# A change to a kernel

A Trainium2 kernel in raw Bass. Each change is traced through the code before it is run; then its result is given, and at the end why.

## The inputs

The reference program's inputs, by name, type and shape:

~~~text
L0_attn_x: float32 [1, 2048, 128]
L0_attn_Wq: float32 [128, 1024]
L0_attn_bq: float32 [1024]
L0_attn_Wk: float32 [128, 1024]
L0_attn_bk: float32 [1024]
L0_attn_Wv: float32 [128, 1024]
L0_attn_bv: float32 [1024]
L0_attn_Wo: float32 [1024, 128]
L0_attn_bo: float32 [128]
L0_ffn_gate_w: float32 [128, 8]
L0_ffn_w1: float32 [8, 128, 512]
L0_ffn_b1: float32 [8, 512]
L0_ffn_w2: float32 [8, 512, 128]
L0_ffn_b2: float32 [8, 128]
~~~

## The kernel

This version passes the check below. Parts that the changes do not touch are left out, as marked.

~~~python
import math
from contextlib import ExitStack
import numpy as np
import concourse.bass as bass
from concourse import mybir
ALU = mybir.AluOpType
ACT = mybir.ActivationFunctionType
AX = mybir.AxisListType
F32 = mybir.dt.float32
F32R = mybir.dt.float32r
U32 = mybir.dt.uint32
I32 = mybir.dt.int32
P = 128
T, D = 2048, 128
H, DH = 16, 64
HD = H * DH
E, F = 8, 512
EPS = 1e-5
DEN_MIN = 1e-6
NC = T // P
SC = 4
NS = NC // SC
ST = SC * P
NP = H // 2
VW = DH + 1
CS = 2 * VW
GH = 4
NG = H // GH
FB = F // P
QK_JOBS = 2 * NP
V_JOBS = 2 * SC
K_JOBS = 2 * SC
GROUPS = SC * NG
PH = 2 * GH
PAIRS = GROUPS // 2
V_AT = {2 * _m + 2: _m for _m in range(V_JOBS - 1)}
K_ORDER = ((0, 0), (1, 0), (2, 0), (0, 1), (1, 1), (2, 1), (3, 0), (3, 1))
K_AT = {6: 0, 8: 1, 10: 2, 11: 3, 12: 4, 14: 5, 15: 6}
COMB_AT, BIAS_AT, BIAS_AFTER = 7, 9, 4
OT_AT, WO_AT, YT_AT, GATE_AT = 3, 5, 11, 14
STATS_AFTER, NORM_AFTER, NORMED_AFTER, YLOW_AFTER, BEST_AFTER = 1, 2, 3, 5, 6
TB = P
UNITS = tuple((i, range(SC)) for i in range(NS - 1)) + ((NS - 1, range(2)), (NS - 1, range(2, SC)))
NU = len(UNITS)
def full_after(tokens):
    return -(-(2 * tokens - E * (TB - 1)) // TB)
TABLES = (2, 4)
FIRST = (0, full_after(T - SC * P))
NB = (2 * T + E * (TB - 1)) // TB
COUNT = (FIRST[1], NB - FIRST[1])
PITCH = 2 * T
PLACES = E * PITCH - T
ROW = D + 2
QC = E * T // TB
BR = T // P
SPREAD = ((0, 4), (4, 8))
ONE_Q, FULL_Q, START_Q, E_Q, AT_Q = 48, 56, 57, 58, 59
YR, ZR, WR, XR = 10, 8, 6, 4
def moe_block(nc, x, Wq, bq, Wk, bk, Wv, bv, Wo, bo, gate_w, w1, b1, w2, b2,
              c_rot, c_pair, c_ident, c_small, c_tri, c_ids, out, ybuf, zbuf):
    with ExitStack() as ctx:
        def sb(name, shape, dt=F32):
            return ctx.enter_context(nc.sbuf_tensor(name, shape, dt))
        def sem(name):
            return ctx.enter_context(nc.semaphore(name))
        ps = ctx.enter_context(nc.psum_tensor("ps", [P, 8, 512], F32))
        x_sb = sb("x_sb", [P, NC, D])
        wo_sb = sb("wo_sb", [P, NP, D])
        gate_sb = sb("gate_sb", [P, E])
        gate_hi = sb("gate_hi", [P, E], F32R)
        gate_lo = sb("gate_lo", [P, E], F32R)
        brows = sb("brows", [2 * NP, P])
        bcols = sb("bcols", [P, 2 * NP])
        b1q = sb("b1q", [QC, F])
        bv_all = sb("bv_all", [P, HD])
        bo_all = sb("bo_all", [P, D])
        b2_sb = sb("b2_sb", [P, D])
        rot = sb("rot", [P, 4, NC])
        pair = sb("pair", [P, SC, P])
        ident = sb("ident", [P, P])
        small = sb("small", [P, 64])
        iota = small[:, 0:E]
        tri = sb("tri", [P, 2, P], F32R)
        ids = sb("ids", [P, 2, NC], U32)
        blank = sb("blank", [P, BR, ROW])
        neg_half = sb("neg_half", [P, NC])
        mv = sb("mv", [P, NC, 2])
        st6 = sb("st6", [P, NC, 6])
        rstd = sb("rstd", [P, NC])
        veps = sb("veps", [P, NC])
        xh = sb("xh", [P, SC, D])
        xT_hi = sb("xT_hi", [P, ST], F32R)
        xT_lo = sb("xT_lo", [P, ST], F32R)
        cs4 = sb("cs4", [P, 4, SC])
        am = sb("am", [P, 2, 2, PH // 2, P])
        state = sb("state", [P, NP, CS])
        tcs = sb("tcs", [P, 2, H, VW])
        rden = sb("rden", [P, 2, H])
        dmax = sb("dmax", [P, 2, H])
        on = sb("on", [P, 2, H, DH])
        oT = sb("oT", [P, 2, NP, P])
        mv2 = sb("mv2", [P, SC, 2])
        st62 = sb("st62", [P, SC, 6])
        rstd2 = sb("rstd2", [P, SC])
        veps2 = sb("veps2", [P, SC])
        yr = sb("yr", [P, 2, SC, ROW])
        yT_hi = sb("yT_hi", [P, ST], F32R)
        yT_lo = sb("yT_lo", [P, ST], F32R)
        lg = sb("lg", [P, SC, E])
        top = sb("top", [P, SC, E])
        idx = sb("idx", [P, SC, E], U32)
        idxf = sb("idxf", [P, SC, 2])
        warm = sb("warm", [P, 1])
        holder = sb("holder", [P, 1])
        gap = sb("gap", [P, SC])
        th = sb("th", [P, SC])
        hot = sb("hot", [P, 2, SC, E])
        hotw = sb("hotw", [P, 2, SC, E])
        any2 = sb("any2", [P, SC, E], F32R)
        cnt = sb("cnt", [P, E])
        pos = sb("pos", [P, SC, E])
        sel = sb("sel", [P, 2, SC, E])
        slot = sb("slot", [P, 2, SC], U32)
        nq8 = sb("nq8", [QC, E])
        nq = sb("nq", [QC, 1])
        ex = [sb(f"ex{k}", [QC, 2], F32R) for k in range(len(TABLES))]
        free = sb("free", [QC, 2])
        early = sb("early", [QC, 2])
        match = sb("match", [QC, NB])
        b1t = sb("b1t", [P, FB, NB])
        tab = sb("tab", [1, 2, NB], I32)
        comb = sb("comb", [P, SC, E])
        combT = sb("combT", [P, SC, P])
        yb = [sb(f"yb{k}", [P, ROW]) for k in range(3)]
        w1b = [sb(f"w1b{k}", [P, F]) for k in range(2)]
        xb = sb("xb", [P, XR, P])
        acc = x_sb
        attn = ExitStack()
        def sb_attn(name, shape, dt=F32):
            return attn.enter_context(nc.sbuf_tensor(name, shape, dt))
        W = sb_attn("W", [P, 6, HD], F32R)
        w_hi = [W[:, 2 * k, :] for k in range(3)]
        w_lo = [W[:, 2 * k + 1, :] for k in range(3)]
        qT = sb_attn("qT", [P, NP, ST])
        kT = sb_attn("kT", [P, NP, ST])
        kn = sb_attn("kn", [P, SC, HD])
        w_in = [kn[:, k, :] for k in (3, 1, 2)]
        os = sb_attn("os", [P, 2, 2, 2 * CS])
        vb = os[:].rearrange("p a r n -> p (a r n)")[:, 0:HD].rearrange("p (a n) -> p a n", a=2)
        vcs = sb_attn("vcs", [P, SC, H, 2, VW])
        attn.close()
        w2_sb = sb("w2_sb", [P, E, F])
        w1b += [sb(f"w1b{k}", [P, F]) for k in range(2, WR)]
        zin = sb("zin", [P, 2, NC, D])
        hT = sb("hT", [P, 2, FB, P])
        yb += [sb(f"yb{k}", [P, ROW]) for k in range(3, YR)]
        z = sb("z", [P, ZR, D])
        x_in = [sem(f"x_in{k}") for k in range(NS)]
        pair_in = [sem(f"pair_in{c}") for c in range(SC)]
        wl_in = [sem(f"wl_in{k}") for k in range(3)]
        w1_in = [sem(f"w1_in{k}") for k in range(WR)]
        w2_in = sem("w2_in")
        b1_in = sem("b1_in")
        yb_in = [sem(f"yb_in{k}") for k in range(YR)]
        z_out = [sem(f"z_out{k}") for k in range(ZR)]
        zin_in = [sem(f"zin_in{k}") for k in range(NS)]
        tri_in = sem("tri_in")
        blank_out = sem("blank_out")
        y_out = [sem(f"y_out{k}") for k in range(NU)]
        brow_in = sem("brow_in")
        row_in = sem("row_in")
        c_in = sem("c_in")
        stored = sem("stored")
        memsets = sem("memsets")
        bT_ps = sem("bT_ps")
        bT_ok = sem("bT_ok")
        whi_ok = sem("whi_ok")
        wlo_ok = sem("wlo_ok")
        bn1_ok = sem("bn1_ok")
        mv1_ok = sem("mv1_ok")
        var1 = sem("var1")
        rstd1_ok = sem("rstd1_ok")
        xh_ok = sem("xh_ok")
        xT_ps = sem("xT_ps")
        xThi_ok = sem("xThi_ok")
        xTlo_ok = sem("xTlo_ok")
        big_ps = sem("big_ps")
        big_ok = sem("big_ok")
        v_ps = sem("v_ps")
        v_add = sem("v_add")
        v_rot = sem("v_rot")
        kn_ps = sem("kn_ps")
        kn_ok = sem("kn_ok")
        cs_ok = sem("cs_ok")
        vone = sem("vone")
        sc_ps = sem("sc_ps")
        am_ok = sem("am_ok")
        o_ps = sem("o_ps")
        os_ok = sem("os_ok")
        tcs_ok = sem("tcs_ok")
        st_ok = sem("st_ok")
        dmax_ok = sem("dmax_ok")
        rden_ok = sem("rden_ok")
        on_ok = sem("on_ok")
        oT_ps = sem("oT_ps")
        oT_ok = sem("oT_ok")
        wo_ps = sem("wo_ps")
        x2_open = sem("x2_open")
        x2_ok = sem("x2_ok")
        bn2_ok = sem("bn2_ok")
        mv2_ok = sem("mv2_ok")
        var2 = sem("var2")
        rstd2_ok = sem("rstd2_ok")
        yh_ok = sem("yh_ok")
        yT_ps = sem("yT_ps")
        yThi_ok = sem("yThi_ok")
        yTlo_ok = sem("yTlo_ok")
        lg_ps = sem("lg_ps")
        lg_ok = sem("lg_ok")
        top_ok = sem("top_ok")
        gap_ok = sem("gap_ok")
        th_ok = sem("th_ok")
        idx_ok = sem("idx_ok")
        idxf_ok = sem("idxf_ok")
        wts_ok = sem("wts_ok")
        hot_ok = sem("hot_ok")
        hotw_ok = sem("hotw_ok")
        any_ok = sem("any_ok")
        comb_ok = sem("comb_ok")
        cT_ps = sem("cT_ps")
        cT_ok = sem("cT_ok")
        b2_ps = sem("b2_ps")
        acc0_ok = sem("acc0_ok")
        tri_ok = sem("tri_ok")
        rows_ok = sem("rows_ok")
        rank_ps = sem("rank_ps")
        sel_ok = sem("sel_ok")
        pos_ok = sem("pos_ok")
        cnt_ok = sem("cnt_ok")
        slot_ok = sem("slot_ok")
        nq8_ok = sem("nq8_ok")
        nq_ok = sem("nq_ok")
        ex_ok = sem("ex_ok")
        early_ok = sem("early_ok")
        free_ok = sem("free_ok")
        pre_ps = sem("pre_ps")
        match_ok = sem("match_ok")
        tab_ps = sem("tab_ps")
        tab_ok = sem("tab_ok")
        xb_ps = sem("xb_ps")
        xb_ok = sem("xb_ok")
        h_ps = sem("h_ps")
        h_ok = sem("h_ok")
# ... lines 254 to 283 left out
            def pair_in_next(i, c):
                sp.wait_ge(am_ok, i * PAIRS + (c + 1) * 2)
                sp.dma_start(pair[:, c, :], c_pair[:, (i + 1) * SC + c, :]).then_inc(pair_in[c], 16)
            def blank_next(e):
                sp.dma_start(ybuf[e * PITCH:e * PITCH + T, :].rearrange("(p s) w -> p (s w)", p=P),
                             blank[:].rearrange("p s w -> p (s w)")).then_inc(blank_out, 16)
# ... lines 290 to 311 left out
            def load_block(b):
                if b >= YR:
                    sp.wait_ge(z_out[(b - YR) % ZR], 16 * ((b - YR) // ZR + 1))
                at = sp.value_load(tab[0:1, 1, b:b + 1], min_val=0, max_val=PLACES)
                sp.dma_start(yb[b % YR][:], ybuf[bass.ds(at, TB), :]).then_inc(yb_in[b % YR], 16)
                if b >= WR:
                    sp.wait_ge(h_ps, 2 * (b - WR) + 2)
                sp.dma_start(w1b[b % WR][:], w1[bass.ds(at // PITCH, 1), :, :].rearrange("e p n -> p (e n)")
                             ).then_inc(w1_in[b % WR], 16)
            def unit_landed(u):
                sp.wait_ge(y_out[u], 16 * 2 * len(UNITS[u][1]))
# ... lines 323 to 344 left out
        def _(pool):
# ... lines 346 to 349 left out
            def first_root(k):
                pool.wait_ge(var1, k + 1)
                pool.tensor_tensor(rstd[:, k * SC:(k + 1) * SC], veps[:, k * SC:(k + 1) * SC],
                                   neg_half[:, 0:SC], ALU.pow).then_inc(rstd1_ok, 1)
# ... lines 354 to 360 left out
            def normalise(i, c):
                pool.wait_ge(rden_ok, i * SC + c + 1)
                if c >= 2:
                    pool.wait_ge(oT_ps, i * 2 * SC + 2 * (c - 1))
                pool.tensor_tensor(on[:, c % 2, :, :], tcs[:, c % 2, :, 0:DH],
                                   rden[:, c % 2, :, None].broadcast_to([P, H, DH]), ALU.mult
                                   ).then_inc(on_ok, 1)
            def open_residual(i):
                pool.wait_ge(xh_ok, (i + 1) * SC)
                tile = x_sb[:, i * SC:(i + 1) * SC, :]
                pool.tensor_tensor(tile, tile, bo_all[:, None, :].broadcast_to([P, SC, D]), ALU.add).then_inc(x2_open, 1)
            def root(u):
                n = len(UNITS[u][1])
                pool.wait_ge(var2, u + 1)
                pool.tensor_tensor(rstd2[:, 0:n], veps2[:, 0:n], neg_half[:, 0:n], ALU.pow).then_inc(rstd2_ok, 1)
            def second_rows(u):
                i, cs = UNITS[u]
                here = slice(cs[0], cs[-1] + 1)
                if 1 <= u <= NS - 1:
                    pool.wait_ge(y_out[u - 1], 16 * 2 * SC)
                pool.tensor_copy(yr[:, :, here, D].bitcast(U32), ids[:, :, i * SC + cs[0]:i * SC + cs[-1] + 1])
                pool.wait_ge(yh_ok, u + 1)
                pool.tensor_copy(yr[:, 1, here, 0:D], yr[:, 0, here, 0:D]).then_inc(rows_ok, 1)
            def rows_out(u, m):
                cs = UNITS[u][1]
                if m == 0:
                    pool.wait_ge(rows_ok, u + 1)
                    pool.wait_ge(slot_ok, u + 1)
                    pool.wait_ge(wts_ok, u + 1)
                    if u == 0:
                        pool.wait_ge(blank_out, 16 * (E + 1))
                k, c = m // len(cs), cs[m % len(cs)]
                pool.indirect_dma_start(ybuf, bass.IndirectOffsetOnAxis(ap=slot[:, k, c:c + 1], axis=0),
                                        yr[:, k, c, :], None).then_inc(y_out[u], 16)
            def attention(i):
                if i >= 1:
                    root(i - 1)
                    second_rows(i - 1)
                for c in range(SC):
                    if i >= 1 and c < 2:
                        pool.wait_ge(oT_ps, (i - 1) * 2 * SC + 2 * (c + SC - 1))
                    if i == 0 and c == 1:
                        pool.wait_ge(tri_ok, 1)
                    if c == 0:
                        if i == 0:
                            pool.wait_ge(c_in, 16 * 4)
                        open_residual(i)
                    normalise(i, c)
                    if i == NS - 1 and c == 2:
                        root(NS - 1)
                    if i >= 1 and c < len(SPREAD):
                        for m in range(*SPREAD[c]):
                            rows_out(i - 1, m)
            def results_out(b):
                pool.wait_ge(z_ok, b + 1)
                pool.indirect_dma_start(zbuf, bass.IndirectOffsetOnAxis(ap=yb[b % YR][:, D:D + 1].bitcast(U32), axis=0),
                                        z[:, b % ZR, :], None, bounds_check=2 * T - 1, oob_is_err=False).then_inc(z_out[b % ZR], 16)
# ... lines 418 to 447 left out
            def turn_out(i, c):
                for half in range(2):
                    act.wait_ge(oT_ps, i * 2 * SC + 2 * c + half + 1)
                    act.activation(oT[:, c % 2, half * 4:half * 4 + 4, :],
                                   ps[:, 6 + half, :].rearrange("p (a b) -> p a b", b=P), ACT.Copy
                                   ).then_inc(oT_ok, 1)
            def front(i, tail):
                def keys(m):
                    act.wait_ge(kn_ps, i * K_JOBS + m + 1)
                    c, half = K_ORDER[m]
                    act.activation(kn[:, c, half * 512:half * 512 + 512], ps[:, 5, :], ACT.Copy).then_inc(kn_ok, 1)
                for j in range(QK_JOBS):
                    if j in K_AT:
                        keys(K_AT[j])
                    dst = (kT if j < NP else qT)[:, j % NP, :]
                    col = (NP if j < NP else 0) + j % NP
                    act.wait_ge(big_ps, i * QK_JOBS + j + 1)
                    act.activation(dst, ps[:, j % 4, :], ACT.Relu, bias=bcols[:, col:col + 1]).then_inc(big_ok, 1)
                    if tail and j == OT_AT:
                        turn_out(i - 1, SC - 1)
                    if tail and j == YT_AT:
                        y_turned(i - 1, 6)
                    if i >= 2 and j == COMB_AT:
                        comb_turned(i - 2)
                keys(K_JOBS - 1)
            def y_turned(u, bank):
                n = len(UNITS[u][1]) * P
                act.wait_ge(yT_ps, u + 1)
                act.activation(yT_hi[:, 0:n], ps[:, bank, 0:n], ACT.Copy).then_inc(yThi_ok, 1)
            def share(u):
                cs = UNITS[u][1]
                act.wait_ge(gap_ok, u + 1)
                act.activation(th[:, cs[0]:cs[-1] + 1], gap[:, cs[0]:cs[-1] + 1], ACT.Tanh, scale=0.5).then_inc(th_ok, 1)
            def x_turned(i):
                act.wait_ge(xT_ps, i + 1)
                act.activation(xT_hi[:], ps[:, 6, :], ACT.Copy).then_inc(xThi_ok, 1)
            def comb_turned(i):
                act.wait_ge(cT_ps, i + 1)
                if i >= 1:
                    act.wait_ge(b2_ps, i)
                act.wait_ge(memsets, 4)
                act.activation(combT[0:E, :, :], ps[0:E, 7, :].rearrange("p (a b) -> p a b", b=P), ACT.Copy).then_inc(cT_ok, 1)
            def out_sums(i, n):
                act.wait_ge(o_ps, i * GROUPS + n + 1)
                if n == 0:
                    act.wait_ge(v_rot, i * V_JOBS + V_JOBS)
                if n >= 2:
                    act.wait_ge(tcs_ok, i * GROUPS + n - 1)
                act.activation(os[:, n % 2, :, 0:CS], ps[:, 2 + 2 * (n % 2):4 + 2 * (n % 2), CS:2 * CS],
                               ACT.Copy).then_inc(os_ok, 1)
            def attention(i, tail):
                for n in range(GROUPS - 2):
                    c, g = n // NG, n % NG
                    if g == 2 and c >= 1:
                        turn_out(i, c - 1)
                    out_sums(i, n)
                    if tail and n == 1:
                        share(i - 1)
                    if i == 0 and n == 1:
                        act.wait_ge(tri_in, 16 * 2)
                        act.activation(tri[:].rearrange("p s (h d) -> p (s h) d", d=DH), on[:, 1, 0:4, :], ACT.Copy
                                       ).then_inc(tri_ok, 1)
                    if n == GROUPS - 5 and i + 1 < NS:
                        x_turned(i + 1)
                turn_out(i, SC - 2)
            def last_pair(i):
                out_sums(i, GROUPS - 2)
                out_sums(i, GROUPS - 1)
# ... lines 516 to 521 left out
            def hidden(b):
                if b == 0:
                    act.wait_ge(tab_ok, 1)
                if b == FIRST[1]:
                    act.wait_ge(tab_ok, 2)
                if b >= 2:
                    act.wait_ge(z_ps, b - 1)
                for f in range(FB):
                    if f % 2 == 0:
                        act.wait_ge(h_ps, b * 2 + f // 2 + 1)
                    act.activation(hT[:, b % 2, f, :], ps[:, b % 2 * 2 + f // 2, f % 2 * P:f % 2 * P + P], ACT.Gelu,
                                   bias=b1t[:, f, b:b + 1]).then_inc(h_ok, 1)
# ... lines 534 to 559 left out
        def _(dve):
            def norm1_stats(k):
                dve.wait_ge(x_in[k], 16)
                for c in range(k * SC, (k + 1) * SC):
                    last = dve.bn_stats(st6[:, c, :], x_sb[:, c, :])
                last.then_inc(bn1_ok, 1)
                dve.wait_ge(bn1_ok, k + 1)
                for c in range(k * SC, (k + 1) * SC):
                    last = dve.bn_aggr(mv[:, c, :], st6[:, c, :])
                last.then_inc(mv1_ok, 1)
                dve.wait_ge(mv1_ok, k + 1)
                dve.tensor_scalar(veps[:, k * SC:(k + 1) * SC], mv[:, k * SC:(k + 1) * SC, 1], EPS, None, ALU.add
                                  ).then_inc(var1, 1)
            def normed(i):
                for c in range(SC):
                    dve.tensor_scalar(xh[:, c, :], x_sb[:, i * SC + c, :],
                                      mv[:, i * SC + c, 0:1], rstd[:, i * SC + c:i * SC + c + 1],
                                      ALU.subtract, ALU.mult).then_inc(xh_ok, 1)
            def low_half(k, count):
                dve.wait_ge(whi_ok, count)
                dve.tensor_tensor(w_lo[k][:], w_in[k], f32(w_hi[k][:]), ALU.subtract).then_inc(wlo_ok, 1)
            def angles(i):
                dve.tensor_copy(cs4[:], rot[:, :, i * SC:(i + 1) * SC]).then_inc(cs_ok, 1)
            def x_low(i):
                dve.wait_ge(xThi_ok, i + 1)
                dve.tensor_tensor(xT_lo[:], ps[:, 6, :], f32(xT_hi[:]), ALU.subtract).then_inc(xTlo_ok, 1)
            def ones_columns(i):
                dve.wait_ge(cs_ok, i + 1)
                for c in range(SC):
                    for s in range(2):
                        last = dve.tensor_copy(vcs[:, c, :, s, DH], cs4[:, s, c:c + 1].broadcast_to([P, H]))
                last.then_inc(vone, 1)
# ... lines 592 to 605 left out
            def front(i, tail):
                angles(i)
                ones_columns(i)
                for m in range(V_JOBS):
                    if m == V_JOBS - 1:
                        if not tail:
                            dve.wait_ge(c_in, 16 * 4)
                        masked(i, 0)
                    if not tail and 4 <= m < NS + 3:
                        norm1_stats(m - 3)
                    values(i, m, tail)
                    if not tail and m == 0:
                        low_half(0, 3)
                        dve.wait_ge(whi_ok, 4)
                        dve.tensor_tensor(gate_lo[:], gate_sb[:], f32(gate_hi[:]), ALU.subtract).then_inc(wlo_ok, 1)
                    if tail and m == STATS_AFTER:
                        norm2_stats(i - 1)
                    if tail and m == NORM_AFTER:
                        norm2(i - 1)
                    if tail and m == NORMED_AFTER:
                        normed2(i - 1)
                    if i >= 2 and m == BIAS_AFTER:
                        open_sum(i - 2)
                    if tail and m == YLOW_AFTER:
                        y_low(i - 1)
                    if tail and m == BEST_AFTER:
                        best_two(i - 1)
            def masked(i, p):
                c = p // 2
                if p % 2 == 0:
                    dve.wait_ge(pair_in[c], i * 16 + 16)
                dve.wait_ge(sc_ps, i * PAIRS + p + 1)
                if p >= 2:
                    dve.wait_ge(o_ps, i * GROUPS + 2 * p - 2)
                dve.tensor_tensor(am[:, p % 2, :, :, :],
                                  ps[:, 0:2, :].rearrange("p r (q t) -> p r q t", t=P),
                                  pair[:, c, None, None, :].broadcast_to([P, 2, PH // 2, P]), ALU.mult).then_inc(am_ok, 1)
            def taken(i, n, opening=False):
                c, g = n // NG, n % NG
                if g == 0 and c >= 2:
                    dve.wait_ge(on_ok, i * SC + c - 1)
                dve.wait_ge(os_ok, i * GROUPS + n + 1)
                ob = ps[:, 2 + 2 * (n % 2):4 + 2 * (n % 2), 0:CS]
                dve.tensor_tensor(state[:, 2 * g:2 * g + 2, :], ps[:, 2 + 2 * (n % 2):4 + 2 * (n % 2), 2 * CS:3 * CS],
                                  state[:, 2 * g:2 * g + 2, :], ALU.add).then_inc(st_ok, 1)
                taker = tcs[:, c % 2, g * GH:(g + 1) * GH, :].rearrange("p (r b) v -> p r (b v)", r=2)
                if opening:
                    dve.tensor_copy(taker, ob).then_inc(tcs_ok, 1)
                else:
                    dve.scalar_tensor_tensor(out=taker, in0=os[:, n % 2, :, 0:CS], scalar=cs4[:, 2, c:c + 1],
                                             in1=ob, op0=ALU.mult, op1=ALU.add).then_inc(tcs_ok, 1)
                if g == NG - 1:
                    dve.wait_ge(tcs_ok, i * GROUPS + n + 1)
                    dve.tensor_scalar(dmax[:, c % 2, :], tcs[:, c % 2, :, DH], cs4[:, 3, c:c + 1], None, ALU.max
                                      ).then_inc(dmax_ok, 1)
                    dve.wait_ge(dmax_ok, i * SC + c + 1)
                    dve.reciprocal(rden[:, c % 2, :], dmax[:, c % 2, :]).then_inc(rden_ok, 1)
            def residual(i, c, count=1):
                dve.wait_ge(wo_ps, i * SC + c + count)
                tile = acc[:, i * SC + c:i * SC + c + count, :]
                dve.tensor_tensor(tile, ps[:, 7, 0:count * D].rearrange("p (c d) -> p c d", d=D), tile, ALU.add
                                  ).then_inc(x2_ok, count)
            def norm2_stats(u):
                i, cs = UNITS[u]
                if cs[-1] == SC - 1:
                    residual(i, SC - 1)
                dve.wait_ge(x2_ok, i * SC + cs[-1] + 1)
                dve.memset(holder[:], 0.0)
                for m, c in enumerate(cs):
                    last = dve.bn_stats(st62[:, m, :], acc[:, i * SC + c, :])
                last.then_inc(bn2_ok, 1)
            def norm2(u):
                n = len(UNITS[u][1])
                dve.wait_ge(bn2_ok, u + 1)
                dve.memset(holder[:], 0.0)
                for m in range(n):
                    last = dve.bn_aggr(mv2[:, m, :], st62[:, m, :])
                last.then_inc(mv2_ok, 1)
                dve.wait_ge(mv2_ok, u + 1)
                dve.tensor_scalar(veps2[:, 0:n], mv2[:, 0:n, 1], EPS, None, ALU.add).then_inc(var2, 1)
            def normed2(u):
                i, cs = UNITS[u]
                dve.wait_ge(rstd2_ok, u + 1)
                if 1 <= u <= NS - 1:
                    dve.wait_ge(y_out[u - 1], 16 * 2 * SC)
                for m, c in enumerate(cs):
                    last = dve.tensor_scalar(yr[:, 0, c, 0:D], acc[:, i * SC + c, :], mv2[:, m, 0:1], rstd2[:, m:m + 1],
                                             ALU.subtract, ALU.mult)
                last.then_inc(yh_ok, 1)
            def y_low(u, bank=6):
                n = len(UNITS[u][1]) * P
                dve.wait_ge(yThi_ok, u + 1)
                dve.tensor_tensor(yT_lo[:, 0:n], ps[:, bank, 0:n], f32(yT_hi[:, 0:n]), ALU.subtract).then_inc(yTlo_ok, 1)
            def best_two(u, bank=7):
                cs = UNITS[u][1]
                n, here = len(cs), slice(cs[0], cs[-1] + 1)
                dve.wait_ge(lg_ps, u + 1)
                dve.tensor_copy(lg[:, here, :], ps[:, bank, 0:n * E].rearrange("p (c e) -> p c e", e=E)).then_inc(lg_ok, 1)
                dve.wait_ge(lg_ok, u + 1)
                dve.memset(holder[:], 0.0)
                for c in cs:
                    last = dve.max(top[:, c, :], lg[:, c, :])
                last.then_inc(top_ok, 1)
                dve.wait_ge(top_ok, u + 1)
                dve.tensor_tensor(gap[:, here], top[:, here, 0], top[:, here, 1], ALU.subtract).then_inc(gap_ok, 1)
                for c in cs:
                    last = dve.max_index(idx[:, c, :], top[:, c, :], lg[:, c, :])
                last.then_inc(idx_ok, 1)
                dve.wait_ge(idx_ok, u + 1)
                dve.tensor_copy(idxf[:, here, :], idx[:, here, 0:2]).then_inc(idxf_ok, 1)
                each = [P, 2, n, E]
                dve.wait_ge(idxf_ok, u + 1)
                if u >= 1:
                    dve.wait_ge(rank_ps, u)
                dve.tensor_tensor(hot[:, :, here, :], iota[:, None, None, :].broadcast_to(each),
                                  idxf[:, here, :].rearrange("p c k -> p k c")[:, :, :, None].broadcast_to(each),
                                  ALU.is_equal).then_inc(hot_ok, 1)
                dve.wait_ge(hot_ok, u + 1)
                dve.tensor_tensor(any2[:, here, :], hot[:, 0, here, :], hot[:, 1, here, :], ALU.add).then_inc(any_ok, 1)
            def shares(u):
                cs = UNITS[u][1]
                here = slice(cs[0], cs[-1] + 1)
                wts = yr[:, :, here, D + 1]
                dve.wait_ge(th_ok, u + 1)
                dve.tensor_scalar(wts[:, 0, :], th[:, here], 0.5, 0.5, ALU.mult, ALU.add)
                dve.tensor_scalar(wts[:, 1, :], th[:, here], -0.5, 0.5, ALU.mult, ALU.add).then_inc(wts_ok, 1)
            def combine(i):
                dve.wait_ge(wts_ok, i + 1 if i < NS - 1 else NU)
                if i >= 1:
                    dve.wait_ge(cT_ps, i)
                dve.tensor_tensor(hotw[:], hot[:], yr[:, :, :, D + 1][:, :, :, None].broadcast_to([P, 2, SC, E]), ALU.mult
                                  ).then_inc(hotw_ok, 1)
                dve.wait_ge(hotw_ok, i + 1)
                dve.tensor_tensor(comb[:], hotw[:, 0, :, :], hotw[:, 1, :, :], ALU.add).then_inc(comb_ok, 1)
            def places(u, bank=6):
                cs = UNITS[u][1]
                n, here = len(cs), slice(cs[0], cs[-1] + 1)
                dve.wait_ge(rank_ps, u + 1)
                dve.wait_ge(cnt_ok, u + 1)
                dve.tensor_tensor(pos[:, here, :], ps[:, bank, 0:n * E].rearrange("p (c e) -> p c e", e=E),
                                  cnt[:, None, :].broadcast_to([P, n, E]), ALU.add).then_inc(pos_ok, 1)
                dve.wait_ge(pos_ok, u + 1)
                dve.tensor_tensor(cnt[:], ps[:, bank, n * E:n * E + E], cnt[:], ALU.add).then_inc(cnt_ok, 1)
                dve.tensor_tensor(sel[:, :, here, :], hot[:, :, here, :],
                                  pos[:, None, here, :].broadcast_to([P, 2, n, E]), ALU.mult).then_inc(sel_ok, 1)
                dve.wait_ge(sel_ok, u + 1)
                if 1 <= u <= NS - 1:
                    dve.wait_ge(y_out[u - 1], 16 * 2 * SC)
                with nc.allow_low_precision(reason="whole numbers below 2**24"):
                    dve.tensor_reduce(slot[:, :, here], sel[:, :, here, :], AX.X, ALU.add).then_inc(slot_ok, 1)
            def full_blocks(t):
                last = t == len(TABLES) - 1
                dve.wait_ge(cnt_ok, TABLES[t] + 2)
                dve.tensor_tensor(nq8[:], cnt[0:QC, :], small[0:QC, ONE_Q:ONE_Q + E], ALU.mult).then_inc(nq8_ok, 1)
                dve.wait_ge(nq8_ok, t + 1)
                dve.tensor_reduce(nq[:], nq8[:], AX.X, ALU.add).then_inc(nq_ok, 1)
                dve.wait_ge(nq_ok, t + 1)
                dve.wait_ge(free_ok, t + 1)
                at = START_Q if last else FULL_Q
                dve.scalar_tensor_tensor(out=ex[t][:], in0=nq[:].broadcast_to([QC, 2]), scalar=small[0:QC, at:at + 1],
                                         in1=free[:], op0=ALU.is_gt if last else ALU.is_ge, op1=ALU.mult
                                         ).then_inc(ex_ok, 1)
            def match_blocks(t, bank=7):
                n = COUNT[t]
                dve.wait_ge(pre_ps, t + 1)
                if t < len(TABLES) - 1:
                    dve.scalar_tensor_tensor(out=early[:], in0=ps[0:QC, bank, 256:258], scalar=float(n), in1=f32(ex[t][:]),
                                             op0=ALU.is_lt, op1=ALU.mult).then_inc(early_ok, 1)
                    dve.wait_ge(early_ok, t + 1)
                    dve.tensor_tensor(free[:], free[:], early[:], ALU.subtract).then_inc(free_ok, 1)
                dve.scalar_tensor_tensor(out=match[:, 0:n], in0=small[0:QC, 0:n], scalar=ps[0:QC, bank, 256:257],
                                         in1=f32(ex[t][:, 0:1]).broadcast_to([QC, n]),
                                         op0=ALU.is_equal, op1=ALU.mult).then_inc(match_ok, 1)
            def table(t, bank=7):
                n, at = COUNT[t], FIRST[t]
                dve.wait_ge(tab_ps, t + 1)
                dve.tensor_copy(b1t[:, :, at:at + n], ps[:, bank, 352:352 + FB * n].rearrange("p (b n) -> p b n", n=n))
                dve.tensor_copy(tab[:, 0, at:at + n], ps[0:1, bank, 256:256 + n])
                dve.tensor_scalar(tab[:, 1, at:at + n], ps[0:1, bank, 288:288 + n], float(PLACES), None, ALU.add
                                  ).then_inc(tab_ok, 1)
            def open_sum(i, bank=7):
                dve.wait_ge(b2_ps, i + 1)
                tile = acc[:, i * SC:(i + 1) * SC, :]
                dve.tensor_tensor(tile, ps[:, bank, :].rearrange("p (c d) -> p c d", d=D), tile, ALU.add
                                  ).then_inc(acc0_ok, 1)
            def finish(i):
                taken(i, GROUPS - 2)
                taken(i, GROUPS - 1)
                residual(i, SC - 2)
            def attention(i, tail):
                for p in range(1, PAIRS):
                    masked(i, p)
                    if p % 2 == 1 and p > 4:
                        if p == 5:
                            dve.wait_ge(x2_open, i + 1)
                        residual(i, p // 2 - 2)
                    if tail and p == 1:
                        places(i - 1)
                    if i == NS - 1 and p == 5:
                        match_blocks(0)
                    if i == NS - 1 and p == 6:
                        table(0)
                    if i == NS - 1 and p == PAIRS - 1:
                        norm2_stats(i)
                        norm2(i)
                    for n in (2 * p - 2, 2 * p - 1):
                        taken(i, n, opening=not tail and n < NG)
                        if i == NS - 1 and n == GROUPS - 4:
                            normed2(i)
                    if tail and p == 1:
                        shares(i - 1)
                        combine(i - 1)
                    if i == NS - 1 and p == 2:
                        full_blocks(0)
                    if p == 4 and i + 1 < NS:
                        if not tail:
                            dve.wait_ge(rstd1_ok, NS)
                        normed(i + 1)
                    if p == 6 and i + 1 < NS:
                        x_low(i + 1)
            norm1_stats(0)
            dve.wait_ge(rstd1_ok, 1)
            normed(0)
            low_half(1, 1)
            x_low(0)
            low_half(2, 2)
            dve.wait_ge(row_in, 16 * 3)
            front(0, False)
            dve.wait_ge(memsets, 4)
            attention(0, False)
            for i in range(1, NS):
                finish(i - 1)
                if i == 1:
                    dve.tensor_copy(cnt[:], small[:, 40:48]).then_inc(cnt_ok, 1)
                    dve.memset(free[:], 1.0).then_inc(free_ok, 1)
                front(i, True)
                attention(i, True)
            def first_rows():
                dve.wait_ge(xT_ps, NS + 1)
                dve.tensor_copy(xb[:, 0:2, :], ps[:, 6, 0:2 * P].rearrange("p (b r) -> p b r", b=2)).then_inc(xb_ok, 2)
            def block_rows(b):
                dve.wait_ge(xb_ps, b - 1)
                dve.tensor_copy(xb[:, b % XR, :], ps[:, 5, b % 2 * P:b % 2 * P + P]).then_inc(xb_ok, 1)
            def weighed(b):
                dve.wait_ge(z_ps, b + 1)
                if b >= ZR:
                    dve.wait_ge(z_out[b % ZR], 16 * (b // ZR))
                dve.tensor_scalar(z[:, b % ZR, :], ps[:, 4, 0:D], yb[b % YR][:, D + 1:D + 2], None, ALU.mult
                                  ).then_inc(z_ok, 1)
            def add_results(k):
                dve.wait_ge(zin_in[k], 32)
                tile = acc[:, k * SC:(k + 1) * SC, :]
                dve.tensor_tensor(tile, tile, zin[:, 0, k * SC:(k + 1) * SC, :], ALU.add).then_inc(sum_ok, 1)
                dve.wait_ge(sum_ok, k + 1)
                dve.tensor_tensor(tile, tile, zin[:, 1, k * SC:(k + 1) * SC, :], ALU.add).then_inc(out_ok, 1)
            first_rows()
            y_low(NS - 1, 7)
            taken(NS - 1, GROUPS - 2)
            taken(NS - 1, GROUPS - 1)
            residual(NS - 1, SC - 2)
            best_two(NS - 1, 5)
            block_rows(2)
            norm2_stats(NS)
            norm2(NS)
            places(NS - 1)
            shares(NS - 1)
            weighed(0)
            normed2(NS)
            block_rows(3)
            weighed(1)
            block_rows(4)
            y_low(NS, 7)
            weighed(2)
            block_rows(5)
            best_two(NS, 7)
            weighed(3)
            block_rows(6)
            weighed(4)
            places(NS, 7)
            shares(NS)
            full_blocks(1)
            block_rows(7)
            weighed(5)
            match_blocks(1, 6)
            block_rows(8)
            weighed(6)
            block_rows(9)
            weighed(7)
            table(1, 6)
            block_rows(10)
            weighed(8)
            for b in range(9, NB):
                if b + 2 < NB:
                    block_rows(b + 2)
                weighed(b)
                if b == 10:
                    open_sum(NS - 2)
                    combine(NS - 1)
                if b == 12:
                    open_sum(NS - 1)
            dve.wait_ge(acc0_ok, NS)
            for k in range(NS):
                add_results(k)
        @block.tensor
        def _(pe):
            mm = pe.matmul
            def split3(o, a, b, part_a, part_b):
                mm(o, part_a(a[0]), part_b(b[0]), start=True, stop=False)
                mm(o, part_a(a[0]), part_b(b[1]), start=False, stop=False)
                return mm(o, part_a(a[1]), part_b(b[0]), start=False, stop=True)
            def turn_x(i):
                for c in range(SC):
                    pe.wait_ge(xh_ok, i * SC + c + 1)
                    last = pe.transpose(ps[:, 6, c * P:(c + 1) * P], xh[:, c, :], ident[:])
                last.then_inc(xT_ps, 1)
            def front(i, tail):
                pe.wait_ge(xThi_ok, i + 1)
                pe.wait_ge(xTlo_ok, i + 1)
                def block(j):
                    if j >= 4:
                        pe.wait_ge(big_ok, i * QK_JOBS + j - 3)
                    if not tail and j == NP:
                        pe.wait_ge(whi_ok, 3)
                        pe.wait_ge(wlo_ok, 3)
                    w, b = 1 if j < NP else 0, j % NP
                    split3(ps[:, j % 4, :], (w_hi[w], w_lo[w]), (xT_hi, xT_lo),
                           lambda t: t[:, b * P:(b + 1) * P], lambda t: t[:]).then_inc(big_ps, 1)
                def values(m):
                    if m >= 1:
                        pe.wait_ge(v_add, i * V_JOBS + m)
                    if not tail and m == 0:
                        pe.wait_ge(whi_ok, 2)
                        pe.wait_ge(wlo_ok, 2)
                    c, half = m // 2, m % 2
                    split3(ps[:, 4, :], (xT_hi, xT_lo), (w_hi[2], w_lo[2]),
                           lambda t: t[:, c * P:(c + 1) * P], lambda t: t[:, half * 512:half * 512 + 512]
                           ).then_inc(v_ps, 1)
                def keys(m):
                    c, half = K_ORDER[m]
                    if m == 0:
                        pe.wait_ge(big_ok, i * QK_JOBS + NP // 2)
                    elif half == 1:
                        pe.wait_ge(big_ok, i * QK_JOBS + NP)
                    if m >= 1:
                        pe.wait_ge(kn_ok, i * K_JOBS + m)
                    for q in range(4):
                        last = pe.transpose(ps[:, 5, q * P:(q + 1) * P], kT[:, half * 4 + q, c * P:(c + 1) * P], ident[:])
                    last.then_inc(kn_ps, 1)
                for j in range(QK_JOBS):
                    if tail and j == 2:
                        pe.wait_ge(tcs_ok, i * GROUPS)
                    if j in K_AT:
                        keys(K_AT[j])
                    block(j)
                    if j in V_AT:
                        values(V_AT[j])
                    if tail and j == OT_AT:
                        turn_out(i - 1, SC - 1)
                    if tail and j == WO_AT:
                        project(i - 1, SC - 1)
                    if tail and j == YT_AT:
                        turn_y(i - 1)
                    if i >= 2 and j == COMB_AT:
                        pe.wait_ge(x2_ok, i * SC)
                        turn_comb(i - 2)
                    if i >= 2 and j == BIAS_AT:
                        biases(i - 2)
                    if tail and j == GATE_AT:
                        if i >= 2:
                            pe.wait_ge(acc0_ok, i - 1)
                        gate(i - 1)
                scores(i, 0)
                values(V_JOBS - 1)
                keys(K_JOBS - 1)
                if tail:
                    ranks(i - 1)
            def scores(i, p):
                if p == 0:
                    pe.wait_ge(big_ok, i * QK_JOBS + QK_JOBS - 2)
                c = p // 2
                if p == 1:
                    pe.wait_ge(big_ok, i * QK_JOBS + QK_JOBS)
                if p >= 1:
                    pe.wait_ge(am_ok, i * PAIRS + p)
                for b in range(PH // 2):
                    for r in range(2):
                        rows, of = slice(64 * r, 64 * r + 64), p % 2 * (PH // 2) + b
                        last = mm(ps[:, r, b * P:(b + 1) * P], kT[rows, of, c * P:(c + 1) * P],
                                  qT[rows, of, c * P:(c + 1) * P], start=True, stop=True)
                last.then_inc(sc_ps, 1)
            def before(i, n):
                c, g = n // NG, n % NG
                if n == 1:
                    pe.wait_ge(v_add, i * V_JOBS + V_JOBS)
                    pe.wait_ge(kn_ok, i * K_JOBS + K_JOBS)
                if n >= 2:
                    pe.wait_ge(tcs_ok, i * GROUPS + n - 1)
                if c >= 1:
                    pe.wait_ge(st_ok, i * GROUPS + n - NG + 1)
                for q in range(2):
                    for r in range(2):
                        rows = slice(64 * r, 64 * r + 64)
                        mm(ps[:, 2 + 2 * (n % 2) + r, 0:2 * CS].rearrange("p (s b v) -> p b s v", s=2, b=2)[:, q, :, :],
                           qT[rows, 2 * g + q, c * P:(c + 1) * P],
                           state[rows, 2 * g + q, :].rearrange("p (s v) -> p s v", s=2),
                           start=(q == 0), stop=False, skip_group_check=True)
            def within(i, n, opening):
                c, g = n // NG, n % NG
                pe.wait_ge(am_ok, i * PAIRS + n // 2 + 1)
                if opening and n == 1:
                    pe.wait_ge(v_add, i * V_JOBS + V_JOBS)
                    pe.wait_ge(kn_ok, i * K_JOBS + K_JOBS)
                if opening and n >= 2:
                    pe.wait_ge(tcs_ok, i * GROUPS + n - 1)
                if g == 0:
                    pe.wait_ge(v_rot, i * V_JOBS + 2 * c + 2)
                    pe.wait_ge(kn_ok, i * K_JOBS + 2 * c + 2)
                    pe.wait_ge(vone, i + 1)
                for q in range(2):
                    for r in range(2):
                        for t in (64, 0):
                            mm(ps[t:t + 64, 2 + 2 * (n % 2) + r, q * VW:q * VW + VW],
                               am[:, n // 2 % 2, r, (2 * g + q) % (PH // 2), t:t + 64],
                               vcs[:, c, g * GH + 2 * r + q, 0, :],
                               start=(opening and q == 0), stop=True, skip_group_check=True)
                for q in range(2):
                    for r in (1, 0):
                        last = mm(ps[64 * r:64 * r + 64, 2 + 2 * (n % 2) + q, 2 * CS:3 * CS],
                                  kn[:, c, (2 * g + q) * P + r * DH:(2 * g + q) * P + (r + 1) * DH],
                                  vcs[:, c, g * GH + 2 * r + q, :, :].rearrange("p s v -> p (s v)"),
                                  start=True, stop=True, skip_group_check=True)
                last.then_inc(o_ps, 1)
            def outputs(i, p, opening=False):
                for n in (2 * p, 2 * p + 1):
                    if not opening:
                        before(i, n)
                for n in (2 * p, 2 * p + 1):
                    within(i, n, opening)
            def turn_out(i, c):
                pe.wait_ge(on_ok, i * SC + c + 1)
                for half in range(2):
                    if half == 1 and c >= 1:
                        pe.wait_ge(x2_ok, i * SC + c)
                    for q in range(4):
                        pr = half * 4 + q
                        last = pe.transpose(ps[:, 6 + half, q * P:(q + 1) * P],
                                            on[:, c % 2, 2 * pr:2 * pr + 2, :].rearrange("p h d -> p (h d)"),
                                            ident[:])
                    last.then_inc(oT_ps, 1)
            def project(i, c):
                pe.wait_ge(oT_ok, i * 2 * SC + 2 * c + 2)
                for pr in range(NP):
                    last = mm(ps[:, 7, 0:D], oT[:, c % 2, pr, :], wo_sb[:, pr, :], start=(pr == 0), stop=(pr == NP - 1))
                last.then_inc(wo_ps, 1)
            def turn_y(u, bank=6):
                pe.wait_ge(yh_ok, u + 1)
                for m, c in enumerate(UNITS[u][1]):
                    last = pe.transpose(ps[:, bank, m * P:(m + 1) * P], yr[:, 0, c, 0:D], ident[:])
                last.then_inc(yT_ps, 1)
            def gate(u, bank=7):
                pe.wait_ge(yThi_ok, u + 1)
                pe.wait_ge(yTlo_ok, u + 1)
                for c in range(len(UNITS[u][1])):
                    last = split3(ps[:, bank, c * E:(c + 1) * E], (yT_hi, yT_lo), (gate_hi, gate_lo),
                                  lambda t: t[:, c * P:(c + 1) * P], lambda t: t[:])
                last.then_inc(lg_ps, 1)
            def turn_comb(i):
                pe.wait_ge(comb_ok, i + 1)
                for c in range(SC):
                    last = pe.transpose(ps[0:E, 7, c * P:(c + 1) * P], comb[:, c, :], ident[:])
                last.then_inc(cT_ps, 1)
            def biases(i):
                pe.wait_ge(cT_ok, i + 1)
                for c in range(SC):
                    last = mm(ps[:, 7, c * D:(c + 1) * D], combT[:, c, :], b2_sb[:], start=True, stop=True)
                last.then_inc(b2_ps, 1)
            def ranks(u, bank=6):
                cs = UNITS[u][1]
                n = len(cs)
                pe.wait_ge(any_ok, u + 1)
                pe.wait_ge(tri_ok, 1)
                mm(ps[:, bank, 0:n * E], tri[:, 0, :], any2[:, cs[0]:cs[-1] + 1, :].rearrange("p c e -> p (c e)"),
                   start=True, stop=False, skip_group_check=True)
                for m in range(n):
                    last = mm(ps[:, bank, (m + 1) * E:(n + 1) * E].rearrange("p (c e) -> p c e", e=E), tri[:, 1, :],
                              any2[:, cs[m], None, :].broadcast_to([P, n - m, E]), start=False, stop=True,
                              skip_group_check=True)
                last.then_inc(rank_ps, 1)
            def blocks_before(t, bank=7):
                pe.wait_ge(ex_ok, t + 1)
                mm(ps[0:QC, bank, 256:258], tri[0:QC, 0, 0:QC], ex[t][:], start=True, stop=True,
                   skip_group_check=True).then_inc(pre_ps, 1)
            def block_table(t, bank=7):
                n = COUNT[t]
                pe.wait_ge(match_ok, t + 1)
                pe.wait_ge(b1_in, 16 * E)
                for f in range(FB):
                    mm(ps[:, bank, 352 + f * n:352 + (f + 1) * n], b1q[:, f * P:(f + 1) * P], match[:, 0:n],
                       start=True, stop=True, skip_group_check=True)
                mm(ps[0:1, bank, 256:256 + n], small[0:QC, E_Q:E_Q + 1], match[:, 0:n], start=True, stop=True,
                   skip_group_check=True)
                mm(ps[0:1, bank, 288:288 + n], small[0:QC, AT_Q:AT_Q + 1], match[:, 0:n], start=True, stop=True,
                   skip_group_check=True).then_inc(tab_ps, 1)
            def first_rows():
                for b in range(2):
                    pe.wait_ge(yb_in[b], 16)
                    last = pe.transpose(ps[:, 6, b * P:b * P + P], yb[b][:, 0:D], ident[:])
                last.then_inc(xT_ps, 1)
            def attention(i, tail):
                for p in range(1, PAIRS + 1):
                    if p < PAIRS:
                        scores(i, p)
                    if i == NS - 1 and p == 6:
                        pe.wait_ge(oT_ok, i * 2 * SC + 4)
                        block_table(0)
                    if i == NS - 1 and p == PAIRS:
                        pe.wait_ge(oT_ok, i * 2 * SC + 2 * (SC - 2) + 1)
                        first_rows()
                        pe.wait_ge(oT_ok, i * 2 * SC + 2 * (SC - 1))
                        turn_y(i, 7)
                    outputs(i, p - 1, opening=not tail and p <= 2)
                    if p % 2 == 1 and p >= 3:
                        if p == 3 and tail:
                            pe.wait_ge(cnt_ok, i + 1)
                        if p == 5 and i == NS - 1:
                            pe.wait_ge(match_ok, 1)
                        if p == PAIRS - 1 and i + 1 < NS:
                            pe.wait_ge(xThi_ok, i + 2)
                            pe.wait_ge(xTlo_ok, i + 2)
                        turn_out(i, p // 2 - 1)
                    if p % 2 == 0 and p >= 4:
                        if i == NS - 1 and p == 4:
                            pe.wait_ge(oT_ok, i * 2 * SC + 2)
                            blocks_before(0)
                        if i == NS - 1 and p == 6:
                            pe.wait_ge(tab_ok, 1)
                        if i == NS - 1 and p == PAIRS:
                            pe.wait_ge(yTlo_ok, NS)
                        project(i, p // 2 - 2)
                    if p == PAIRS - 2 and i + 1 < NS:
                        pe.wait_ge(oT_ok, i * 2 * SC + 3)
                        turn_x(i + 1)
# ... lines 1148 to 1159 left out
            def block_rows(b):
                pe.wait_ge(yb_in[b % YR], 16 * (b // YR) + 16)
                if b == 2:
                    pe.wait_ge(tcs_ok, NS * GROUPS)
                    pe.wait_ge(st_ok, NS * GROUPS)
                    pe.wait_ge(lg_ok, NS)
                if b >= 3:
                    pe.wait_ge(xb_ok, b)
                pe.transpose(ps[:, 5, b % 2 * P:b % 2 * P + P], yb[b % YR][:, 0:D], ident[:]).then_inc(xb_ps, 1)
# ... lines 1169 to 1183 left out
            def down(b):
                which = pe.value_load(tab[0:1, 0, b:b + 1], min_val=0, max_val=E - 1)
                if b == 0:
                    pe.wait_ge(w2_in, 16 * E)
                if b >= 1:
                    pe.wait_ge(z_ok, b)
                for f in range(FB):
                    if f % 2 == 0:
                        pe.wait_ge(h_ok, b * FB + f + 2)
                    w = w2_sb[:, bass.ds(which, 1), f * D:(f + 1) * D].rearrange("p e n -> p (e n)")
                    last = mm(ps[:, 4, 0:D], hT[:, b % 2, f, :], w, start=(f == 0), stop=(f == FB - 1))
                last.then_inc(z_ps, 1)
            def step(b):
                if b + 2 < NB:
                    block_rows(b + 2)
                if b + 1 < NB:
                    hidden(b + 1)
                down(b)
# ... lines 1202 to 1238 left out
_INS = ["L0_attn_x", "L0_attn_Wq", "L0_attn_bq", "L0_attn_Wk", "L0_attn_bk", "L0_attn_Wv", "L0_attn_bv",
# ... lines 1240 to 1264 left out
def heads_in_blocks(a):
    parts = a.reshape(-1, NG, 2, 2, DH).transpose(0, 1, 3, 2, 4)
    return np.ascontiguousarray(parts).reshape(a.shape)
def kernel(**inputs):
# ... lines 1269 to 1275 left out
    args = [nc.dram_tensor(n, a.shape, mybir.dt.from_np(a.dtype), kind="ExternalInput").ap()
            for n, a in arrays.items()]
    out = nc.dram_tensor("out", (1, T, D), F32, kind="ExternalOutput").ap()
    ybuf = nc.dram_tensor("ybuf", (PLACES + TB, ROW), F32).ap()
    zbuf = nc.dram_tensor("zbuf", (2 * T, D), F32).ap()
# ... lines 1281 to 1284 left out
~~~

## The check

Each version is built for the chip and then run in the instruction-level simulator with its race detector on. The run must end, and the outputs must be finite and agree with the reference within bounds. A version can fail by a data race, a semaphore race, a deadlock, NaN or inf, wrong values, a read of memory that it has not written, or a refusal by the build. The simulator fills memory that was never written with NaN and refuses most reads of bytes that still belong to an earlier tile.

## Change 1, to the kernel above

~~~diff
--- before.py
+++ after.py
@@ -50,7 +50,7 @@
 COUNT = (FIRST[1], NB - FIRST[1])
 PITCH = 2 * T
 PLACES = E * PITCH - T
-ROW = D + 2
+ROW = D + 16
 QC = E * T // TB
 BR = T // P
 SPREAD = ((0, 4), (4, 8))
@@ -837,6 +837,7 @@
                 finish(i - 1)
                 if i == 1:
                     dve.tensor_copy(cnt[:], small[:, 40:48]).then_inc(cnt_ok, 1)
+                    dve.memset(yr[:, :, :, D + 2:ROW], 0.0)
                     dve.memset(free[:], 1.0).then_inc(free_ok, 1)
                 front(i, True)
                 attention(i, True)
~~~

### Trace

1. Hunks in order.
- Hunk 1: `ROW` goes from 130 to 144. It sizes `blank`, `yr`, every `yb[k]` and the DRAM tensor `ybuf`, and the rows moved by `blank_next`, `rows_out` and `load_block`.
- Hunk 2: a VectorE `memset(yr[:, :, :, D + 2:ROW], 0.0)` at `i == 1`, columns 130 to 143, with no increment. It stands between the `cnt` copy and `dve.memset(free[:], 1.0).then_inc(free_ok, 1)`.

2. Space. Growth per partition is 14 words, or 56 bytes, per row: `blank` 16 × 56 = 896, `yr` 8 × 56 = 448, `yb0..2` 168, so 1512 bytes below the attention region; `yb3..9` add 392 after `attn.close()`. The attention region holds the peak. Bytes before the change:
- Up to `cs4`: x_sb 8192, wo_sb 4096, gates 96, brows 512, bcols 64, b1q 2048, bv_all 4096, bo_all 512, b2_sb 512, rot 256, pair 2048, ident 512, small 256, tri 1024, ids 128, blank 8320, statistics 704, xh 2048, xT 4096, cs4 64: 39584.
- am 8192, state 4160, tcs 8320, rden and dmax 256, on 8192, oT 8192, second statistics 160, yr 4160, yT 4096: 45728.
- Routing tiles: lg, top, idx 384; idxf to th 72; hot and hotw 512; any2 128; cnt 32; pos 128; sel 256; slot 32; nq8 to early 68; match 156 (NB = 5112 // 128 = 39); b1t 624; tab 312; comb 128; combT 2048; yb 1560; w1b 4096; xb 2048: 12584.
- Attention: W 24576, qT, kT, kn 49152, os 4160, vcs 4 × 16 × 2 × 65 × 4 = 33280: 111168.

The sum is 209064, and 210576 after the change. The Trainium skill's page "SBUF — State Buffer" gives about 208 KiB usable. That leaves about 2,250 bytes before alignment padding, whose rule the Trainium skill does not say. Roughly 70 tensors padded by at most 31 bytes each would still fit. The later phase (w2_sb 16384, w1b 8192, zin 16384, hT 4096, yb 4032, z 4096) is far smaller.

3. Column indices. `D` (id) and `D + 1` (weight) keep their places in `yr` and `yb`. Steps of 144 elements are legal, and `blank` and `ybuf` both take `ROW`, so 16 × 144 words per partition agree on both sides. The memset that fills `blank` is left out. No printed compute instruction reads columns 130 to 143; only DMAs move them.

4. The new memset itself: an fp32 SBUF target on VectorE, pattern [128, 2, 4, 14], element aligned. Its neighbours write `cnt` and `free`, which are other bytes. Other writers of `yr` touch `0:D`, `D` and `D + 1` only, so no write overlaps it.

5. Who reads the new bytes first? `rows_out(0, 0)` on GpSimd, in `attention(1)` at `c == 0`, with source `yr[:, k, c, :]`, all 144 columns. Its waits at `m == 0` are `rows_ok >= 1`, `slot_ok >= 1`, `wts_ok >= 1` and `blank_out >= 144`. The memset increments nothing, so no wait names it directly.

6. Does a chain of waits cover it? `slot_ok` = 1 comes from the `tensor_reduce` in `places(0)`, `wts_ok` = 1 from the second `tensor_scalar` in `shares(0)`, and `rows_ok` = 1 follows `yh_ok` = 1 from `normed2(0)` in `front(1, True)` at `m == 3`. All three VectorE instructions come after the memset in program order. The Trainium skill's page "PSUM — Partial Sum Buffer" states that the VectorE queue is strict FIFO and that an increment attached to an engine instruction fires on that instruction's completion. `places(0)` lies a whole `front` later, with self-waits such as `dve.wait_ge(sel_ok, u + 1)` on later VectorE instructions between. The page "VectorE: DVE Perf Modes" warns of stale reads by the very next instruction and says one intervening operation removes them; here dozens intervene. The memset has landed before `slot_ok` reaches 1.

7. Later units. The memset runs once and the pad columns are never rewritten. `rows_out` for u = 1, 2 and the split units 3 and 4 reads the same zeros, for k in 0..1 and c in 0..3, all inside the memset's range. No DMA reads `yr` before the memset, since unit 0 leaves only after `slot_ok`. `load_block` brings in 144-word rows written by either `blank_next` or `rows_out`. Semaphore counts are unchanged, since no DMA or increment was added.

8. Weighing. No printed line shows a fault that is certain. The riskiest new access is the scatter's read of `yr[:, k, c, 130:144]`, closed by `pool.wait_ge(slot_ok, u + 1)` on a later VectorE instruction. The remaining risks are a narrow space margin and the unprinted fill of `blank`. The version is expected to pass.

Verdict before the run: it passes the check (chance of passing: 77 in 100).

### Result

The version passed the check. It also gave the right result on a Trainium2 chip.

## Why change 1 passed

A near version read memory that it had not written, or went out of bounds:

~~~text
RuntimeError: Attempt to read data for sbuf tensor yr (id: 44) accessed memory that's partially uninitialized
~~~

From that version to this one:

~~~diff
--- before.py
+++ after.py
@@ -838,4 +838,5 @@
                 if i == 1:
                     dve.tensor_copy(cnt[:], small[:, 40:48]).then_inc(cnt_ok, 1)
+                    dve.memset(yr[:, :, :, D + 2:ROW], 0.0)
                     dve.memset(free[:], 1.0).then_inc(free_ok, 1)
                 front(i, True)
~~~

The exposed place is the scatter in `rows_out`, whose source `yr[:, k, c, :]` now spans 144 columns. The printed writers fill only `0:D` (`normed2`, `second_rows`), `D` (`second_rows`) and `D + 1` (`shares`), leaving the 14 columns from 130 to 143. The added `dve.memset(yr[:, :, :, D + 2:ROW], 0.0)` fills them once for both `k` and all four `c`.

The near version lacks only that line, and the run stopped on a read of `yr` that was "partially uninitialized". The message names no instruction; the reader is likely that scatter, the only printed access to whole rows of `yr`. In the original kernel `ROW = D + 2`, so the three kinds of writer covered each row. The rule comes from the check and the message: every byte that a DMA such as this scatter reads must have been written, even padding that only a DMA carries.

The memset increments nothing, yet `rows_out` waits on `slot_ok` and `wts_ok`, raised by VectorE instructions a whole `front` later. The Trainium skill's page "PSUM — Partial Sum Buffer" says VectorE's queue is strict FIFO and an increment attached to an instruction fires on its completion. The near version on a chip: not run; no printed compute reads the padding.

The trace in hindsight. The forecast was right. Steps 5 and 6 decided it: the scatter is the first reader of the padding, and `pool.wait_ge(slot_ok, u + 1)` follows the memset. Step 2 is false in "Roughly 70 tensors": the printed code allocates 79 at the peak, 73 before the attention region and 6 in it. The sums 209064 and 210576 recount correctly; 70 × 31 = 2170 would fit, but 79 × 31 = 2449 exceeds the margin, so the step's bound did not prove that the tiles fit. That padding bound was a guess. Steps 3 and 7 rested on left-out lines, the fill of `blank` among them. Step 7's list of writers of `ybuf` is incomplete: `blank_next` for the `E` experts ends at row `PLACES`, where `load_block` may still start, and the wait for `16 * (E + 1)` counts one more fill that is left out. The pass settles both open doubts, space and that fill. Step 4 stated that the other writers touch `0:D`, `D` and `D + 1` only, but the trace did not draw from it that the scatter would read unwritten bytes without the memset, which the near version showed.

To carry over. When a row width constant grows, find each DMA that moves whole rows of the widened tiles and check that the new columns have a writer, ordered before the DMA, for example by a wait on that write's own increment or on that of a later compute instruction of that engine.
